# Zeroing of the relational-sum PSUM banks moved from TensorE to ScalarE, and in-degree counting laid out over 96 partitions

A Trainium2 kernel in raw Bass, reviewed for correctness before it was run.

## The reference

~~~python
import numpy as np
import jax
import jax.numpy as jnp
def _softmax(x, axis=-1):
    return jax.nn.softmax(x, axis=axis)
def _gelu(x):
    return jax.nn.gelu(x, approximate=True)
def _silu(x):
    return jax.nn.silu(x)
def _sigmoid(x):
    return jax.nn.sigmoid(x)
def _layernorm(x, axis=-1, eps=1e-05):
    m = jnp.mean(x, axis=axis, keepdims=True)
    v = jnp.var(x, axis=axis, keepdims=True)
    return (x - m) / jnp.sqrt(v + eps)
def _scatter_add(tgt, idx, src, axis=0):
    return tgt.at[idx].add(src)
def _segment_sum(src, seg, n):
    return jax.ops.segment_sum(src, seg, n)
kernel_name = 'mk_gnn_resnorm_d2_gnn_r8_9bbbae'
def setup_inputs(seed: int=0):
    np.random.seed(seed)
    _w = jnp.asarray
    def _rec_inputs():
        import jax
        import jax.numpy as jnp
        _gk = jax.random.key(seed)
        x = -0.0003713 + 1 * jax.random.normal(jax.random.fold_in(_gk, 1), (12500, 128), jnp.float32)
        _s = jax.random.randint(jax.random.fold_in(_gk, 2), (100000,), 0, 12500, jnp.int32)
        _d = jax.random.randint(jax.random.fold_in(_gk, 3), (100000,), 0, 12500, jnp.int32)
        _loop = jnp.arange(12500, dtype=jnp.int32)
        src = jnp.concatenate([_s, _d, _loop])
        dst = jnp.concatenate([_d, _s, _loop])
        _o = jnp.argsort(dst, stable=True)
        src = src[_o]
        dst = dst[_o]
        edge_type_8 = jax.random.randint(jax.random.fold_in(_gk, 13), (212500,), 0, 8, jnp.int32)
        return (x, src, dst, edge_type_8)
    x, src, dst, edge_type_8 = _rec_inputs()
    def _L0_gnn_setup():
        import jax, jax.numpy as jnp
        import numpy as np
        N_ENT = 12500
        def _rgcn_layer(x, W, SW, b, src, dst, rel):
            xt = jnp.einsum('nd,rde->rne', x, W)
            msg = xt[rel, src]
            agg = jax.ops.segment_sum(msg, dst, num_segments=x.shape[0])
            return jax.nn.relu(agg + x @ SW + b)
        key = jax.random.key(seed)
        ks = jax.random.split(key, 8)
        d, R, E = (128, 8, 75000)
        scale = 1.0 / np.sqrt(d)
        return {'entity_emb': jax.random.normal(ks[0], (N_ENT, d), dtype=jnp.float32), 'w1': jax.random.normal(ks[1], (R, d, d), dtype=jnp.float32) * scale, 'sl1': jax.random.normal(ks[2], (d, d), dtype=jnp.float32) * scale, 'b1': jnp.zeros((d,), dtype=jnp.float32), 'w2': jax.random.normal(ks[3], (R, d, d), dtype=jnp.float32) * scale, 'sl2': jax.random.normal(ks[4], (d, d), dtype=jnp.float32) * scale, 'b2': jnp.zeros((d,), dtype=jnp.float32), 'edge_index': jax.random.randint(ks[5], (2, E), 0, N_ENT, dtype=jnp.int64), 'edge_type': jax.random.randint(ks[6], (E,), 0, R, dtype=jnp.int64)}
    _L0_gnn_all = _L0_gnn_setup()
    _L0_gnn_in = {k: v for k, v in _L0_gnn_all.items() if k in ('w1', 'sl1', 'b1', 'w2', 'sl2', 'b2')}
    del _L0_gnn_all
    def _L1_gnn_setup():
        import jax, jax.numpy as jnp
        import numpy as np
        N_NODES = 12500
        N_EDGES = 400000
        D_IN = 128
        D_HID = 128
        D_OUT = 128
        key = jax.random.key(seed)
        ks = jax.random.split(key, 7)
        x = jax.random.normal(ks[0], (N_NODES, D_IN), dtype=jnp.float32)
        src = jax.random.randint(ks[1], (N_EDGES,), 0, N_NODES, dtype=jnp.int32)
        dst = jax.random.randint(ks[2], (N_EDGES,), 0, N_NODES, dtype=jnp.int32)
        W1 = jax.random.normal(ks[3], (D_IN, D_HID), dtype=jnp.float32) * D_IN ** (-0.5)
        b1 = jax.random.normal(ks[4], (D_HID,), dtype=jnp.float32) * 0.01
        W2 = jax.random.normal(ks[5], (D_HID, D_OUT), dtype=jnp.float32) * D_HID ** (-0.5)
        b2 = jax.random.normal(ks[6], (D_OUT,), dtype=jnp.float32) * 0.01
        return {'x': x, 'src': src, 'dst': dst, 'W1': W1, 'b1': b1, 'W2': W2, 'b2': b2}
    _L1_gnn_all = _L1_gnn_setup()
    _L1_gnn_in = {k: v for k, v in _L1_gnn_all.items() if k in ('W1', 'b1', 'W2', 'b2')}
    del _L1_gnn_all
    return {'x': x, 'src': src, 'dst': dst, 'edge_type_8': edge_type_8, 'L0_gnn_w1': _L0_gnn_in['w1'], 'L0_gnn_sl1': _L0_gnn_in['sl1'], 'L0_gnn_b1': _L0_gnn_in['b1'], 'L0_gnn_w2': _L0_gnn_in['w2'], 'L0_gnn_sl2': _L0_gnn_in['sl2'], 'L0_gnn_b2': _L0_gnn_in['b2'], 'L1_gnn_W1': _L1_gnn_in['W1'], 'L1_gnn_b1': _L1_gnn_in['b1'], 'L1_gnn_W2': _L1_gnn_in['W2'], 'L1_gnn_b2': _L1_gnn_in['b2']}
def reference(x, src, dst, edge_type_8, L0_gnn_w1, L0_gnn_sl1, L0_gnn_b1, L0_gnn_w2, L0_gnn_sl2, L0_gnn_b2, L1_gnn_W1, L1_gnn_b1, L1_gnn_W2, L1_gnn_b2):
    import jax
    import jax.numpy as jnp
    def _L0_gnn_ref(entity_emb, w1, sl1, b1, w2, sl2, b2, edge_index, edge_type):
        import jax, jax.numpy as jnp
        import numpy as np
        N_ENT = 12500
        def _rgcn_layer(x, W, SW, b, src, dst, rel):
            xt = jnp.einsum('nd,rde->rne', x, W)
            msg = xt[rel, src]
            agg = jax.ops.segment_sum(msg, dst, num_segments=x.shape[0])
            return jax.nn.relu(agg + x @ SW + b)
        src, dst = (edge_index[0], edge_index[1])
        x = _rgcn_layer(entity_emb, w1, sl1, b1, src, dst, edge_type)
        x = _rgcn_layer(x, w2, sl2, b2, src, dst, edge_type)
        return x
    def _L1_gnn_ref(x, src, dst, W1, b1, W2, b2):
        import jax, jax.numpy as jnp
        import numpy as np
        N_NODES = 12500
        N_EDGES = 400000
        D_IN = 128
        D_HID = 128
        D_OUT = 128
        N = x.shape[0]
        deg = jax.ops.segment_sum(jnp.ones_like(dst, dtype=jnp.float32), dst, num_segments=N)
        d_invsqrt = jnp.maximum(deg, 1.0) ** (-0.5)
        d_invsqrt = d_invsqrt[:, None]
        feat = jax.nn.relu(x @ W1 + b1)
        h = feat * d_invsqrt
        agg = jax.ops.segment_sum(h[src], dst, num_segments=N)
        feat = feat - agg * d_invsqrt
        return feat @ W2 + b2
    edge_index = jnp.stack([src, dst])
    x = _layernorm(x + _L0_gnn_ref(x, L0_gnn_w1, L0_gnn_sl1, L0_gnn_b1, L0_gnn_w2, L0_gnn_sl2, L0_gnn_b2, edge_index, edge_type_8), axis=-1)
    x = _layernorm(x + _L1_gnn_ref(x, src, dst, L1_gnn_W1, L1_gnn_b1, L1_gnn_W2, L1_gnn_b2), axis=-1)
    return x
_drawn_inputs = setup_inputs
def setup_inputs(seed=0):
    import zlib
    import numpy as np
    out = dict(_drawn_inputs(seed))
    spreads = {'L0_gnn_b1': (0.0, 0.1), 'L0_gnn_b2': (0.0, 0.8)}
    factors = {'L1_gnn_b1': 8.0, 'L1_gnn_b2': 5.92}
    for name, (base, spread) in spreads.items():
        noise = np.random.default_rng([zlib.crc32(name.encode()), seed]).standard_normal(out[name].shape)
        drawn = base * np.exp(spread * noise) if base else spread * noise
        out[name] = jnp.asarray(drawn.astype(out[name].dtype))
    for name, factor in factors.items():
        out[name] = (out[name] * factor).astype(out[name].dtype)
    return out
~~~

## The kernel before

This version passed the check below.

Parts that the change does not touch are left out, as marked.

~~~python
import concourse.bass as bass
from concourse import mybir
from contextlib import ExitStack
F32 = mybir.dt.float32
I32 = mybir.dt.int32
BF16 = mybir.dt.bfloat16
U8 = mybir.dt.uint8
ALU = mybir.AluOpType
ACT = mybir.ActivationFunctionType
AX = mybir.AxisListType
P = 128
D = 128
N = 12500
E = 212500
NREL = 8
EPS = 1e-5
KG = 7
GN = 64
TN = 16
TK = TN * NREL
RING = 8
PAIR = 2
PR = RING // PAIR
PT = PAIR * KG
BUFS = 2
UN = RING * KG
TB = 119
NTB = 14
NT = TB * NTB
NG = NT // KG
IT = NG // RING
TILES = -(-E // P)
class Part:
    def __init__(self, at, tiles):
        self.at, self.tiles, self.groups = at, tiles, len(tiles)
        self.pairs = range(at, at + len(tiles) // PAIR)
    def of(self, h):
        return self.tiles[h - self.at * PAIR]
FULL = Part(0, [KG] * RING)
LEFT = Part(0, [min(KG, TILES - g * KG) for g in range(IT * RING, NG)])
LEFT_PARTS = [Part(0, LEFT.tiles[:PAIR]), Part(1, LEFT.tiles[PAIR:])]
ENDS = len(LEFT.pairs)
NGP = NG // PAIR
OFFS = 16
assert NT % KG == 0 and min(LEFT.tiles) > 0 and NG % PAIR == 0 and RING % PAIR == 0 and PR % BUFS == 0
assert LEFT.groups % PAIR == 0 and BUFS < ENDS < PR and PAIR == BUFS and PT <= OFFS
CH = 436
CB = 4
CP = CH // CB
LASTN = 256
LASTB = LASTN // P
HEAD = N - LASTN
LAG = 2
NCH = IT - LAG + 2
WIDE = HEAD - (NCH - 2) * CH
WIDEP = WIDE // CB
BANK = 512
NB = (NCH - 1) * CB + LASTB
NPAD = -(-N // P) * P
ACC = NPAD + GN
assert CH == CP * CB and CP <= WIDEP <= P and WIDE == WIDEP * CB and LASTN == LASTB * P
NODE_BITS = 5
NODES = 1 << NODE_BITS
COLS = GN // NODES + 1
SPOTS = COLS * NODES
DEG_COLS = NPAD // NODES
assert NPAD % NODES == 0
DEG_PARTS = 4
DEG_ROWS = DEG_COLS // DEG_PARTS
assert DEG_COLS % DEG_PARTS == 0 and DEG_ROWS <= P
SETS = 2
IOTA_BANK = 3
EARLY = [0, PT, PT + KG]
TURN = PR - 1
assert IT % SETS == 1 and PR == 4
assert LEFT_PARTS[1].at + len(LEFT_PARTS[1].pairs) == TURN and max(EARLY) <= PT + KG
class Chain:
    def __init__(self, eng, sem, base):
        self.eng, self.sem, self.base, self.n = eng, sem, base, 0
    def then(self, ins):
        ins.then_inc(self.sem, 1)
        self.n += 1
        self.eng.wait_ge(self.sem, self.base + self.n)
def gate(eng, passed):
    eng.sem_inc(passed, 1)
def bc_last(ap, n):
    return ap.unsqueeze(len(ap.shape)).broadcast_to([*ap.shape, n])
def build(nc, x, src, dst, rel, w1, sl1, b1, w2, sl2, b2, gw1, gb1, gw2, gb2, out):
    with ExitStack() as top:
        def sb(name, shape, dt=F32):
            return top.enter_context(nc.sbuf_tensor(name, shape, dt))
        def scratch(name, *shape):
            return nc.dram_tensor(name, shape, F32, kind="Internal").ap()
        x1_d, part_d, h_d = (scratch(n, N, D) for n in ("x1_d", "part_d", "h_d"))
        dinv_d = scratch("dinv_d", NPAD)
        c = Shared()
        c.W = [sb("w1s", [P, NREL, D]), sb("w2s", [P, NREL, D])]
        c.SL = [sb("sl1s", [P, D]), sb("sl2s", [P, D])]
        c.B = [sb("b1s", [P, 1]), sb("b2s", [P, 1])]
        c.GW = [sb("gw1s", [P, D]), sb("gw2s", [P, D])]
        c.GB = [sb("gb1s", [P, 1]), sb("gb2s", [P, D])]
        c.ident = sb("ident", [P, P])
        c.zeros_bf = sb("zeros_bf", [P, P], BF16)
        c.zeros = c.zeros_bf[:, 0:1].broadcast_to([P, BANK])
        c.one_bf = sb("one_bf", [P, 1], BF16)
        c.eps = sb("eps", [P, 1])
        c.src_i = sb("src_i", [P, NT + UN], I32)
        c.rows = sb("rows", [P, UN, D])
        c.idx = sb("idx", [P, SETS * UN], I32)
        c.node = sb("node", [P, NT])
        c.relf = sb("relf", [P, NT])
        c.lo_b = sb("lo_b", [P, NT])
        c.glo = sb("glo", [P, NG])
        c.key = sb("key", [P, NT])
        c.gs = sb("gs", [P, NG])
        c.off_i = sb("off_i", [1, NGP, OFFS], I32)
        c.gs_i = sb("gs_i", [1, RING + NG], I32)
        c.gs8 = sb("gs8", [1, NG])
        c.step_t, c.step_g, c.carry = sb("step_t", [P, 1]), sb("step_g", [P, 1]), sb("carry", [P, 1])
        c.found = sb("found", [NODES, DEG_COLS + COLS])
        c.deg = sb("deg", [DEG_ROWS, DEG_PARTS, NODES])
        c.dinv = sb("dinv", [P, NB])
        c.acc = sb("acc", [P, ACC])
        c.rounds_i = sb("rounds_i", [1, 2], I32)
        c.top = top
        c.passed = top.enter_context(nc.semaphore("passed"))
        c.over = top.enter_context(nc.semaphore("over"))
        c.psum = [top.enter_context(nc.psum_tensor(f"bank{i}", [P, BANK], F32)) for i in range(8)]
        c.iota = c.psum[IOTA_BANK][:, 0:TK]
        loads = [(c.W[0], w1.rearrange("r i o -> i r o")), (c.W[1], w2.rearrange("r i o -> i r o")),
                 (c.SL[0], sl1), (c.SL[1], sl2), (c.GW[0], gw1), (c.GW[1], gw2),
                 (c.B[0], b1.rearrange("(p a) -> p a", a=1)), (c.B[1], b2.rearrange("(p a) -> p a", a=1)),
                 (c.GB[0], gb1.rearrange("(p a) -> p a", a=1)), (c.GB[1], gb2.partition_broadcast(P))]
        c.early = early = Early(nc, top, c)
        last = Gathers(nc, top, c, "r3", h_d, 1, 2, 1, None)
        second = Gathers(nc, top, c, "r2", x1_d, 0, 1, PAIR, last)
        first = Gathers(nc, top, c, "r1", x, 0, 0, PAIR, second)
        with ExitStack() as ctx:
            prologue = Prologue(nc, ctx, c, early, Blocks(nc, ctx), (dst, src, rel), loads)
            tail = Tail1(nc, ctx, c, x, x1_d)
            one = relational_sum(nc, ctx, c, "r1", first, c.W[0], tail, prologue, None)
        with ExitStack() as ctx:
            tail = Tail2(nc, ctx, c, x, x1_d, part_d, h_d, dinv_d)
# ... lines 144 to 178 left out
class Blocks:
    def __init__(self, nc, ctx):
        def sb(name, shape, dt=F32):
            return ctx.enter_context(nc.sbuf_tensor(f"b_{name}", shape, dt))
        self.spot = sb("spot", [P, NT])
        self.gs_low, self.gs_block, self.gb_i = sb("gs_low", [P, NG], I32), sb("gs_block", [P, NG]), sb("gb_i", [1, NG], I32)
class Early:
    BATCH = CB
    def __init__(self, nc, top, c):
        def sb(name, shape, dt=F32):
            return top.enter_context(nc.sbuf_tensor(f"e_{name}", shape, dt))
# ... lines 190 to 192 left out
        self.chunk_in, self.spread, self.hot, self.found, self.fixed = (
            top.enter_context(nc.semaphore(f"e_{n}")) for n in ("chunk_in", "spread", "hot", "found", "fixed"))
# ... lines 195 to 199 left out
    def prepare(self, dve, ch):
        ch.then(dve.tensor_copy(self.src[:, :], self.c.src_i[:, 0:max(EARLY)]))
        ch.then(dve.tensor_scalar(self.kept[:, :], self.src[:, :], float(HEAD), None, ALU.is_lt))
        ch.then(dve.tensor_scalar(self.idx[:, :], self.src[:, :], float(HEAD - 1), None, ALU.min))
    def of(self, g):
        tiles = range(EARLY[g.turns])
        return [tiles[t:t + self.BATCH] for t in tiles[::self.BATCH]], sum(-(-n // self.BATCH) for n in EARLY[:g.turns])
# ... lines 207 to 209 left out
    def pe(self, pe, g):
        batches, before = self.of(g)
        def spread(b):
            if b >= 2:
                pe.wait_ge(self.hot, before + b - 1)
            for j, t in enumerate(batches[b]):
                mm = pe.matmul(self.spread_ps[b % 2][:, j * P:(j + 1) * P], self.src[:, t:t + 1].broadcast_to([P, P]),
                               self.c.ident[:, :], start=True, stop=True)
            mm.then_inc(self.spread, 1)
        for b in range(2):
            spread(b)
        pe.wait_ge(self.chunk_in, 16 * g.turns)
        for b, tiles in enumerate(batches):
# ... lines 223 to 225 left out
            for j in range(len(tiles)):
                for a in range(LASTB):
                    mm = pe.matmul(self.found_ps[b % 2][:, j * P:(j + 1) * P], self.hots[b % 2][:, a, j * P:(j + 1) * P],
                                   self.chunk[:, a, :], start=(a == 0), stop=(a == LASTB - 1))
            mm.then_inc(self.found, 1)
            if b + 2 < len(batches):
                spread(b + 2)
        pe.wait_ge(self.fixed, before + len(batches))
    def dve(self, dve, g):
        batches, before = self.of(g)
        def hot(b):
            n = len(batches[b]) * P
            dve.wait_ge(self.spread, before + b + 1)
            if b >= 2:
                dve.wait_ge(self.found, before + b - 1)
            for a in range(LASTB):
                ins = dve.tensor_scalar(self.hots[b % 2][:, a, 0:n], self.spread_ps[b % 2][:, 0:n],
                                        self.node[:, a:a + 1], None, ALU.is_equal)
            ins.then_inc(self.hot, 1)
        for b in range(2):
            hot(b)
        for b, tiles in enumerate(batches):
            dve.wait_ge(self.found, before + b + 1)
            for j, t in enumerate(tiles):
                if t % KG == 0 or j == 0:
                    dve.wait_ge(g.landed[t // KG], KG * 16)
                row = self.c.rows[:, g.place(t), :]
                ins = dve.scalar_tensor_tensor(row, row, self.kept[:, t:t + 1], self.found_ps[b % 2][:, j * P:(j + 1) * P],
                                               ALU.mult, ALU.add)
            ins.then_inc(self.fixed, 1)
            if b + 2 < len(batches):
                hot(b + 2)
    def zero(self, act, g, zeroed):
        batches, before = self.of(g)
        zero(act, self.c, self.c.acc[:, self.used:]).then_inc(zeroed, 1)
        act.wait_ge(self.fixed, before + len(batches))
        zero(act, self.c, self.c.acc[:, 0:self.used]).then_inc(zeroed, 1)
class Prologue:
    def __init__(self, nc, ctx, c, early, blocks, edges, loads):
        def sb(name, shape, dt=F32):
            return ctx.enter_context(nc.sbuf_tensor(f"p_{name}", shape, dt))
        def sem(name):
            return c.top.enter_context(nc.semaphore(f"p_{name}"))
# ... lines 269 to 288 left out
    CONSTS = 10
    BANKS = -(-NTB // 4)
    DST, SRC, REL = range(3)
    EARLY_BANK = 7
    def load_edges(self, eng, a):
# ... lines 294 to 300 left out
        eng.dma_start(r[full - before:full - before + 1, NTB - 1, 0:E - full * P],
                      of[full * P:E].rearrange("(p e) -> p e", p=1)).then_inc(done, 16)
    def sync(self, sync):
        sync.dma_start(self.early_i[:, :], self.edges[self.SRC][0:UN * P].rearrange("(p e) -> p e", e=P)
# ... lines 305 to 308 left out
        for to, of in self.loads:
            sync.dma_start(to[:], of).then_inc(self.weights_in, 16)
        sync.wait_ge(self.ready, 1)
    def pool(self, pool):
        c = self.c
        pool.memset(c.ident[:, :], 0.0).then_inc(self.ident, 1)
        pool.wait_ge(self.ident, 1)
        pool.affine_select(out=c.ident[:, :], in_=c.ident[:, :], compare_op=ALU.not_equal, fill=1.0, base=0,
                           pattern=[[-1, P]], channel_multiplier=1).then_inc(self.ident, 1)
        pool.iota(self.due[:, :], [[CH, IT]], base=-(LAG - 1) * CH, channel_multiplier=0,
                  allow_small_or_imprecise_dtypes=True).then_inc(self.consts, 1)
        pool.iota(self.early.node[:, :], [[1, LASTB]], base=HEAD, channel_multiplier=LASTB,
                  allow_small_or_imprecise_dtypes=True).then_inc(self.consts, 1)
        pool.iota(self.iota_sb[:, :], [[1, TK]], base=0, channel_multiplier=0,
                  allow_small_or_imprecise_dtypes=True).then_inc(self.iota_in, 1)
    def bank(self, m, half):
        return self.c.psum[4 * half + m], min(4, NTB - 4 * m)
    def pe(self, pe, idx_ready):
        c = self.c
        pe.wait_ge(self.ident, 2)
        pe.wait_ge(self.dve_cast, 1)
        pe.transpose(c.psum[self.EARLY_BANK][:, 0:UN], self.early_f[:, :], c.ident[0:UN, 0:UN]
                     ).then_inc(self.early_turned, 1)
        def edges(a, half, m):
            bank, n = self.bank(m, half)
            for j in range(n):
                mm = pe.transpose(bank[:, j * TB:(j + 1) * TB], self.rawf[a][:, 4 * m + j, :], c.ident[0:TB, 0:TB])
            mm.then_inc(self.turned, 1)
        def bounds(of, parts, half, m):
            bank, n = self.bank(m, half)
            for j in range(n):
                mm = pe.matmul(bank[0:parts, j * TB:(j + 1) * TB],
                               of[:, 4 * m + j:4 * m + j + 1].broadcast_to([TB, parts]), c.ident[0:TB, 0:TB],
                               start=True, stop=True)
            mm.then_inc(self.turned, 1)
        banks = range(self.BANKS)
        pe.wait_ge(self.dve_cast, 2)
# ... lines 346 to 364 left out
        pe.wait_ge(self.lo_hi_rel_out, 3 * self.BANKS)
        pe.transpose(c.psum[6][0:1, 0:TB], self.widest[:, 0:1], c.ident[0:TB, 0:TB]).then_inc(self.turned, 1)
        pe.wait_ge(self.ready, 1)
    def place(self, eng_copy, to, half, m):
        bank, n = self.bank(m, half)
        return eng_copy(to[:, 4 * m * TB:(4 * m + n) * TB], bank[:, 0:n * TB])
    def act(self, act):
# ... lines 372 to 384 left out
        act.wait_ge(self.consts, self.CONSTS)
        zero(act, c, c.found[:, :]).then_inc(self.zeroed, 1)
        act.wait_ge(self.tiles, 2)
        zero(act, c, c.acc[:, :]).then_inc(self.zeroed, 1)
        act.wait_ge(self.ready, 1)
    def dve(self, dve, t, g):
# ... lines 391 to 395 left out
        dve.wait_ge(self.early_turned, 1)
        dve.tensor_copy(c.idx[:, 0:UN], c.psum[self.EARLY_BANK][:, 0:UN]).then_inc(g.idx_ready, PR)
        for ap, value in ((c.zeros_bf[:, :], 0.0), (c.one_bf[:, :], 1.0), (c.eps[:, :], EPS),
                          (c.src_i[:, NT:], 0), (c.gs_i[:, 0:RING], 0),
# ... lines 400 to 466 left out
def by_group(a):
    return a[:, :].rearrange("p (g k) -> p g k", k=KG)
def zero(act, c, ap):
    return act.copy(ap, c.zeros_bf[0:ap.shape[0], 0:1].broadcast_to([*ap.shape]))
def window_columns(dve, c, ch, gs, start, t2):
# ... lines 472 to 515 left out
FAR = 1048576.0
# ... lines 517 to 547 left out
class Gathers:
    def __init__(self, nc, top, c, tag, table, which, turns, incs, then):
        def sem(name):
            return top.enter_context(nc.semaphore(f"{tag}_{name}"))
# ... lines 552 to 574 left out
    def put(self, act, p, i):
        at = (i & 1) * UN + p * PT
        act.copy(self.c.idx[:, bass.ds(at, PT)], self.c.src_i[:, bass.ds(i * UN + p * PT, PT)]).then_inc(self.idx_ready, 1)
    def take(self, act, p, q, i):
        act.wait_ge(self.idx_ready, (q * (IT + 1) + i - 1) * PR + p + 1)
# ... lines 580 to 602 left out
    def run(self, pool, ready, stored):
        def iteration(q, i, part, set_of, skip=0, first=False):
            at = set_of * UN
            for p in part.pairs:
# ... lines 607 to 648 left out
    def wait_rows(self, pe, part, h, i, k):
        tiles, half = part.of(h), halves(part, h)
        if k == 0:
            pe.wait_ge(self.landed[h], (i * KG + half) * 16)
        elif k == half:
            pe.wait_ge(self.landed[RING + h % PAIR], (tiles - half) * 16)
def relational_sum(nc, ctx, c, tag, g, W, tail, prologue, early):
    def sb(name, shape, dt=F32):
        return ctx.enter_context(nc.sbuf_tensor(f"{tag}_{name}", shape, dt))
    def sem(name):
        return c.top.enter_context(nc.semaphore(f"{tag}_{name}"))
    most, summed = g.most, g.summed
    S = sb("S", [P, BUFS, PT, TK])
    agg = sb("agg", [P, RING, GN, NREL])
    t = [S[:, :, :, :].rearrange("p b k n -> p (b k n)")[:, 0:NT],
           agg[:, :, :, :].rearrange("p h n r -> p (h n r)")[:, 0:NT]]
    counts = prologue is not None
    hot = sb("hot", [P, BUFS, PT, SPOTS], BF16) if counts else None
    placed = sb("placed", [P, BUFS, PAIR, SPOTS], BF16) if counts else None
    hot_ready = sem("hot_ready")
    agg_out = sem("agg_out")
    mixed = sem("mixed")
    added = sem("added")
    cleaned = sem("cleaned")
    counted = sem("counted")
    tallied = sem("tallied")
    steps, table_steps = sem("steps"), sem("table_steps")
    zeroed, zeros = prologue.zeroed if prologue else sem("zeroed"), 2
    agg_ps, mix_ps, cnt_ps = c.psum[0:2], c.psum[2], c.psum[5][0:NODES, 0:PAIR * COLS]
    NIT = 1 + IT + ENDS
    blocks = prologue and prologue.blocks
    def sync(sync):
        g.begin(sync)
        if prologue:
            prologue.sync(sync)
        else:
            early.sync(sync, g)
        tail.start_sync(sync)
        chunks_by(sync, c, g, tail, rounds_of(sync, c, 0, most))
        sync.sem_inc(c.over, 1)
    def scalar(act):
        g.begin(act)
        if prologue:
            prologue.act(act)
        tail.start_act(act)
        if early:
            early.zero(act, g, zeroed)
        rounds = rounds_of(act, c, 0, most)
        with act.Fori(0, rounds) as q:
            act.wait_ge(hot_ready, q * NGP + 1)
            act.wait_ge(mixed, q * NIT + 1)
            gate(act, c.passed)
            zero(act, c, agg[:, :, :, :].rearrange("p h n r -> p (h n r)")).then_inc(cleaned, 1)
            def take_out(n, groups):
                for h in groups:
                    act.wait_ge(summed, n + (h + 1 + RING))
                    act.copy(agg[:, h, :, :], agg_ps[h % BUFS][:, :].rearrange("p (n r) -> p n r", r=NREL)
                             ).then_inc(agg_out, 1)
            def full(i, ch):
                n = act.snap(q * NG + i * RING)
                for p in range(PR):
                    g.take(act, p, q, i + 1)
                act.wait_ge(mixed, q * NIT + i + 2)
                take_out(n, range(2 * PAIR))
                if ch is not None:
                    tail.act_root(act, ch)
                take_out(n, range(2 * PAIR, RING))
            def left(part):
                if part is not None:
                    act.wait_ge(mixed, q * NIT + (IT + 2))
                    take_out(act.snap(q * NG + IT * RING), range(part.at * PAIR, part.at * PAIR + part.groups))
            by_pass(act, q, full, left, nothing, tail.act_root)
            g.again(act, q)
        g.hand_over(act, rounds)
    def gpsimd(pool):
        if prologue:
            prologue.pool(pool)
        g.run(pool, prologue and prologue.ready, tail.stored)
    def tensor(pe):
# ... lines 728 to 736 left out
        with pe.Fori(0, rounds) as q:
# ... lines 738 to 740 left out
            gate(pe, c.passed)
            def mix(j, n, first, groups):
                pe.wait_ge(agg_out, n + BUFS)
                pe.wait_ge(added, q * NIT + j + 1)
                for r in range(NREL):
                    mm = pe.matmul(mix_ps[:, 0:groups * GN], W[:, r, :], agg[:, first:first + groups, :, r],
                                   start=(r == 0), stop=(r == NREL - 1))
                mm.then_inc(mixed, 1)
            def pair(i, part, n, np, p, between=None):
                pb = p % BUFS
                _, offs = nc.values_load_multi_w_load_instructions(
                    c.off_i[0:1, bass.ds(i * PR + p, 1), :], engines=bass.OrderedEngineSet([pe.engine]),
                    min_val=0, max_val=(GN - TN) * NREL, skip_runtime_bounds_check_because="clamped on the chip")
                for j in range(PAIR):
                    h = p * PAIR + j
                    if j == 1 and between is not None:
                        between()
                    pe.wait_ge(agg_out, n + (h + 1))
                    pe.matmul(agg_ps[j][:, :], c.zeros_bf[:, :], c.zeros, start=True, stop=False,
                              skip_group_check=True)
                    if j == 0:
                        pe.wait_ge(hot_ready, np + (p + 1))
                        if counts:
                            pe.wait_ge(tallied, np + (p + 1))
                            for of in range(PAIR):
                                for b in range(COLS):
                                    at = of * COLS + b
                                    mm = pe.matmul(cnt_ps[:, at:at + 1],
                                                   placed[:, pb, of, b * NODES:(b + 1) * NODES], c.one_bf[:, :],
                                                   start=True, stop=True)
                            mm.then_inc(counted, 1)
                    tiles = part.of(h)
                    for k in range(tiles):
                        g.wait_rows(pe, part, h, i, k)
                        mm = pe.matmul(agg_ps[j][:, bass.ds(offs[j * KG + k], TK)], c.rows[:, g.place(h * KG + k), :],
                                       S[:, pb, j * KG + k, :], start=False, stop=(k == tiles - 1),
                                       skip_group_check=True)
                    mm.then_inc(summed, 1)
            def full(i, ch):
                n, np = pe.snap(q * NG + i * RING), pe.snap(q * NGP + i * PR)
                if ch is not None:
                    tail.pe_a(pe, ch)
                pair(i, FULL, n, np, 0)
                if ch is not None:
                    tail.pe_b(pe, ch)
                mix(i, n, 0, RING)
                pair(i, FULL, n, np, 1)
                if ch is not None:
                    tail.pe_c(pe, ch)
                pair(i, FULL, n, np, 2)
                if ch is not None:
                    tail.pe_d(pe, ch)
                    pair(i, FULL, n, np, 3, lambda: tail.pe_e(pe, ch))
                    tail.pe_f(pe, ch)
                else:
                    pair(i, FULL, n, np, 3)
            def left(part):
                n, np = pe.snap(q * NG + IT * RING), pe.snap(q * NGP + IT * PR)
                if part is None:
                    mix(IT, n, 0, RING)
                else:
                    for p in part.pairs:
                        pair(IT, part, n, np, p)
                        mix(IT + 1 + p, n + (p + 1) * PAIR, p * PAIR, PAIR)
            by_pass(pe, q, full, left, tail.pe_early, tail.pe_late)
    def vector(dve):
        g.begin(dve)
        dve.sem_inc(added, 1)
        dve.sem_inc(agg_out, BUFS)
        dve.sem_inc(tallied, 1)
        if prologue:
            prologue.dve(dve, t, g)
        tail.start_dve(dve)
        if early:
            early.dve(dve, g)
        rounds = rounds_of(dve, c, 0, most)
        with dve.If(rounds > 1):
            dve.memset(c.step_t[:, :], 0.0).then_inc(table_steps, 1)
            dve.memset(c.step_g[:, :], 0.0).then_inc(table_steps, 1)
            dve.wait_ge(table_steps, 2)
            gate(dve, c.passed)
        dve.end_ifs()
        def one_hot(p, q, i, ch):
            b = p % BUFS
            at = bass.ds(i * UN + p * PT, PT)
            dve.wait_ge(summed, g.pairs_summed(q, i, p - BUFS + PR))
            if counts:
                ch.then(dve.tensor_tensor(hot[:, b, :, :], spots.unsqueeze(1).broadcast_to([P, PT, SPOTS]),
                                          bc_last(blocks.spot[:, at], SPOTS), ALU.is_equal))
                with nc.allow_low_precision("counts of at most KG"):
                    dve.tensor_reduce(placed[:, b, :, :], hot[:, b, :, :].rearrange("p (j k) n -> p j n k", k=KG), AX.X,
                                      ALU.add)
            dve.tensor_tensor(S[:, b, :, :], c.iota[:, :].unsqueeze(1).broadcast_to([P, PT, TK]),
# ... lines 834 to 844 left out
        with dve.Fori(0, rounds) as q:
# ... lines 846 to 850 left out
            for p in range(BUFS):
                one_hot(p, q, 0, ch)
            dve.wait_ge(zeroed, zeros)
            gate(dve, c.passed)
            def load(table, at, n, most):
                _, values = nc.values_load_multi_w_load_instructions(
                    table[0:1, bass.ds(at, n)], engines=bass.OrderedEngineSet([dve.engine]),
                    min_val=0, max_val=most, skip_runtime_bounds_check_because="clamped on the chip")
                return values
            def add(j, starts, ch):
                dve.wait_ge(mixed, q * NIT + j + 2)
                for w, start in enumerate(starts):
                    window = c.acc[:, bass.ds(start, GN)]
                    ins = dve.tensor_tensor(window, window, mix_ps[:, w * GN:(w + 1) * GN], ALU.add)
                    if w < len(starts) - 1:
                        ch.then(ins)
                ins.then_inc(added, 1)
                dve.wait_ge(added, q * NIT + j + 2)
            def pair(i, part, np, p, blocks_at, ch):
                if counts:
                    first = (p - part.at) * PAIR
                    dve.wait_ge(counted, np + (p + 1))
                    for j in range(PAIR):
                        window = c.found[:, bass.ds(blocks_at[first + j], COLS)]
                        ins = dve.tensor_tensor(window, window, cnt_ps[:, j * COLS:(j + 1) * COLS], ALU.add)
                        if j < PAIR - 1:
                            ch.then(ins)
                    ins.then_inc(tallied, 1)
                if ahead(part, p):
                    one_hot((p + BUFS) % PR, q, i + (p + BUFS) // PR, ch)
            def full(i, chunk):
                np = dve.snap(q * NGP + i * PR)
                ch = Chain(dve, steps, q * round_steps + (i * part_steps(FULL) + first_steps))
                blocks_at = load(blocks.gb_i, i * RING, RING, DEG_COLS) if counts else None
                if chunk is not None:
                    tail.dve_a(dve, chunk)
                pair(i, FULL, np, 0, blocks_at, ch)
                add(i, load(c.gs_i, i * RING, RING, NPAD), ch)
                if chunk is not None:
                    tail.dve_b(dve, chunk)
                pair(i, FULL, np, 1, blocks_at, ch)
                if chunk is not None:
                    tail.dve_c(dve, chunk)
                pair(i, FULL, np, 2, blocks_at, ch)
                if chunk is not None:
                    tail.dve_e(dve, chunk)
# ... lines 897 to 922 left out
def plain_sum(nc, ctx, c, g, tail, early):
    tag = "r3"
    def sb(name, shape, dt=F32):
        return ctx.enter_context(nc.sbuf_tensor(f"{tag}_{name}", shape, dt))
    def sem(name):
        return c.top.enter_context(nc.semaphore(f"{tag}_{name}"))
    most, summed = g.most, g.summed
    S = sb("S", [P, BUFS, PT, GN])
# ... lines 931 to 953 left out
    def tensor(pe):
# ... lines 955 to 958 left out
        with pe.Fori(0, rounds) as q:
            pe.wait_ge(g.cleared, q + 1)
            gate(pe, c.passed)
            def pair(i, part, np, p):
# ... lines 963 to 965 left out
                for j in range(PAIR):
                    h = p * PAIR + j
                    tiles = part.of(h)
                    for k in range(tiles):
                        g.wait_rows(pe, part, h, i, k)
                        mm = pe.matmul(sum_ps[b][:, j * GN:(j + 1) * GN], c.rows[:, g.place(h * KG + k), :],
                                       S[:, b, j * KG + k, :], start=(k == 0), stop=(k == tiles - 1))
                mm.then_inc(summed, 1)
            def full(i, ch):
                np = pe.snap(q * NGP + i * PR)
# ... lines 976 to 985 left out
    def vector(dve):
# ... lines 987 to 993 left out
        def one_hot(p, q, i):
            dve.wait_ge(summed, g.pairs_summed(q, i, p - BUFS + PR))
            dve.tensor_tensor(
                S[:, p % BUFS, :, :], c.iota[:, 0:GN].unsqueeze(1).broadcast_to([P, PT, GN]),
                bc_last(c.key[:, bass.ds(i * UN + p * PT, PT)], GN), ALU.is_equal).then_inc(hot_ready, 1)
        per_table = 4
        with dve.Fori(0, rounds) as q:
# ... lines 1001 to 1015 left out
            def pair(i, part, np, p, starts, ch):
                dve.wait_ge(summed, np + (p + 1 + PR))
                for j, start in enumerate(starts):
                    window = c.acc[:, bass.ds(start, GN)]
                    ins = dve.tensor_tensor(window, window, sum_ps[p % BUFS][:, j * GN:(j + 1) * GN], ALU.add)
                    if j < PAIR - 1:
                        ch.then(ins)
                ins.then_inc(added, 1)
                dve.wait_ge(added, np + (p + 1 + BUFS))
                if part is FULL or p + BUFS < ENDS:
                    one_hot((p + BUFS) % PR, q, i + (p + BUFS) // PR)
# ... lines 1027 to 1083 left out
def every(ch, a):
    return slice(a, a + ch.b * (ch.p - 1) + 1, ch.b)
def turn_rows(pe, ch, to, of, ident):
    for a in range(ch.b):
        mm = pe.transpose(to[:, every(ch, a)], of[0:ch.p, a, :], ident[0:ch.p, 0:ch.p])
    return mm
def turn_nodes(pe, ch, to, of, ident):
    for a in range(ch.b):
        mm = pe.transpose(to[0:ch.p, a * P:(a + 1) * P], of[:, every(ch, a)], ident[:, :])
    return mm
def turn_within(pe, ch, to, of, ident):
    for a in range(ch.b):
        mm = pe.transpose(to[:, a * ch.p:(a + 1) * ch.p], of[0:ch.p, a, :], ident[0:ch.p, 0:ch.p])
    return mm
class Sets:
# ... lines 1099 to 1106 left out
    def sb(self, name, shape):
        return self.ctx.enter_context(self.nc.sbuf_tensor(f"{self.tag}_{name}", shape, F32))
    def sem(self, name):
        return self.c.top.enter_context(self.nc.semaphore(f"{self.tag}_{name}"))
    def sems(self, name):
        return [self.sem(f"{name}{s}") for s in range(2)]
class Tail1:
# ... lines 1114 to 1140 left out
    def pe_a(self, pe, ch):
        pe.wait_ge(self.x_in[ch.s], rows_in(ch))
        turn_rows(pe, ch, self.PT[ch.s], self.xr[ch.s], self.c.ident).then_inc(self.x_turned, 1)
    def pe_b(self, pe, ch):
        pe.wait_ge(self.xT_done, ch.m + 1)
        pe.matmul(self.PS[ch.s][:, 0:ch.n], self.c.SL[0][:, :], self.xT[ch.s][:, 0:ch.n], start=True, stop=True
                  ).then_inc(self.selfed, 1)
    def pe_c(self, pe, ch):
        pe.wait_ge(self.pre_done, ch.m + 1)
        pe.wait_ge(self.y_done, ch.free)
        turn_nodes(pe, ch, self.PO[ch.s], self.pre[ch.s], self.c.ident).then_inc(self.y_turned, 1)
    def pe_d(self, pe, ch):
        pass
# ... lines 1154 to 1189 left out
class Tail2:
# ... lines 1191 to 1242 left out
    def pe_a(self, pe, ch):
        pe.wait_ge(self.x1_in[ch.s], rows_in(ch))
        turn_rows(pe, ch, self.PT[ch.s], self.x1r[ch.s], self.c.ident).then_inc(self.x_turned, 1)
    def pe_b(self, pe, ch):
        pe.wait_ge(self.xT_done, ch.m + 1)
        pe.matmul(self.PS[ch.s][:, 0:ch.n], self.c.SL[1][:, :], self.xT[ch.s][:, 0:ch.n], start=True, stop=True
                  ).then_inc(self.selfed, 1)
    def pe_c(self, pe, ch):
        pe.wait_ge(self.pre_done, ch.m + 1)
        pe.wait_ge(self.p_done, ch.free)
        turn_nodes(pe, ch, self.PO[ch.s], self.pre[ch.s], self.c.ident).then_inc(self.yzf_turned, 1)
    def pe_d(self, pe, ch):
        pe.wait_ge(self.z_done, ch.m + 1)
        turn_within(pe, ch, self.PZ[ch.s], self.zr[ch.s], self.c.ident).then_inc(self.yzf_turned, 1)
    def pe_e(self, pe, ch):
        pe.wait_ge(self.zf_copied, ch.m * 2 + 1)
        pe.matmul(self.PF[ch.s][:, 0:ch.n], self.c.GW[0][:, :], self.zT[ch.s][:, 0:ch.n], start=True, stop=True
                  ).then_inc(self.fv_mm, 1)
    def pe_f(self, pe, ch):
        c = self.c
        pe.wait_ge(self.zf_copied, ch.m * 2 + 2)
        for a in range(ch.b):
            mm = pe.transpose(self.PH[ch.s][0:ch.p, a * P:(a + 1) * P], self.fT[ch.s][:, a * ch.p:(a + 1) * ch.p],
                              c.ident[:, :])
        mm.then_inc(self.yzf_turned, 1)
        for a in range(ch.b):
            mm = pe.matmul(self.PV[ch.s][0:ch.p, a * D:(a + 1) * D], self.fT[ch.s][:, a * ch.p:(a + 1) * ch.p],
                           c.GW[1][:, :], start=True, stop=True)
        mm.then_inc(self.fv_mm, 1)
    def pe_early(self, pe, ch):
        self.pe_a(pe, ch)
        self.pe_b(pe, ch)
    def pe_late(self, pe, ch):
        self.pe_c(pe, ch)
        self.pe_d(pe, ch)
        self.pe_e(pe, ch)
        self.pe_f(pe, ch)
    def act_root(self, act, ch):
        act.wait_ge(self.var_done, ch.m + 1)
        act.activation(self.sd[ch.s][0:ch.p, :, :], self.mv[ch.s][0:ch.p, :, 1:2], ACT.Sqrt,
                       bias=self.c.eps[0:ch.p, 0:1]).then_inc(self.sd_done, 1)
    def start_pe(self, pe):
        c = self.c
        for b in range(DEG_PARTS):
            mm = pe.transpose(self.PD[:, b * NODES:(b + 1) * NODES], c.found[:, b * DEG_ROWS:(b + 1) * DEG_ROWS],
                              c.ident[0:NODES, 0:NODES])
        mm.then_inc(self.degs_turned, 1)
    def start_act(self, act):
        act.wait_ge(self.degs, 1)
        act.activation(self.c.deg[:, :, :], self.c.deg[:, :, :], ACT.Sqrt).then_inc(self.roots, 1)
    def start_dve(self, dve):
        dve.sem_inc(self.p_done, 1)
        dve.wait_ge(self.degs_turned, 1)
        dve.tensor_scalar(self.c.deg[:, :, :], self.PD.rearrange("p (b i) -> p b i", i=NODES), 1.0, None, ALU.max
                          ).then_inc(self.degs, 1)
        dve.wait_ge(self.roots, 1)
        dve.reciprocal(self.c.deg[:, :, :], self.c.deg[:, :, :]).then_inc(self.degs, 1)
    def dve_a(self, dve, ch):
        dve.wait_ge(self.x_turned, ch.m + 2)
        dve.tensor_copy(self.xT[ch.s][:, 0:ch.n], self.PT[ch.s][:, 0:ch.n]).then_inc(self.xT_done, 1)
    def dve_b(self, dve, ch):
        c = self.c
        dve.wait_ge(self.selfed, ch.m + 1)
        dve.scalar_tensor_tensor(self.pre[ch.s][:, 0:ch.n], self.PS[ch.s][:, 0:ch.n], c.B[1][:, 0:1], c.acc[:, ch.cols],
                                 ALU.add, ALU.add).then_inc(self.pre_done, 1)
    def dve_c(self, dve, ch):
        c, p = self.c, slice(0, ch.p)
        dve.wait_ge(self.yzf_turned, ch.m * 3 + 1)
        dve.wait_ge(self.x_in[ch.s], rows_in(ch))
# ... lines 1312 to 1345 left out
class Tail3:
# ... lines 1347 to 1371 left out
    def pe_c(self, pe, ch):
# ... lines 1373 to 1375 left out
        for a in range(ch.b):
            mm = pe.matmul(self.PV[ch.s][0:ch.p, a * D:(a + 1) * D], self.aT[ch.s][:, every(ch, a)], c.GW[1][:, :],
                           start=True, stop=True)
        mm.then_inc(self.v_mm, 1)
    def act_root(self, act, ch):
        act.wait_ge(self.var_done, ch.m + 1)
# ... lines 1382 to 1422 left out
_INS = ['x', 'src', 'dst', 'edge_type_8', 'L0_gnn_w1', 'L0_gnn_sl1', 'L0_gnn_b1', 'L0_gnn_w2', 'L0_gnn_sl2',
        'L0_gnn_b2', 'L1_gnn_W1', 'L1_gnn_b1', 'L1_gnn_W2', 'L1_gnn_b2']
def kernel(**inputs):
# ... lines 1426 to 1431 left out
    for name in _INS:
        a = _np.ascontiguousarray(inputs[name])
        arrays[f"in_{name}_dram"] = a
        args.append(nc.dram_tensor(f"in_{name}_dram", a.shape, _mybir.dt.from_np(a.dtype), kind="ExternalInput").ap())
    o = nc.dram_tensor("out_0_dram", (N, D), _mybir.dt.float32, kind="ExternalOutput").ap()
# ... lines 1437 to 1440 left out
~~~

## The change

The change takes work off TensorE in the relational pass. The zero matmul that opened each group's accumulation is replaced by a ScalarE zero of the bank after its evacuation, with a new `taken` semaphore between copy and zero. Degree counts now need one matmul per group instead of three, giving 96 spots on 96 partitions and one column of `found` per group. `Tail2.start_pe` then folds the three 32-partition blocks, shifted by one column each, into the degree table with accumulating identity matmuls.

~~~diff
--- before.py
+++ after.py
@@ -100,9 +100,8 @@
         c.GW = [sb("gw1s", [P, D]), sb("gw2s", [P, D])]
         c.GB = [sb("gb1s", [P, 1]), sb("gb2s", [P, D])]
         c.ident = sb("ident", [P, P])
         c.zeros_bf = sb("zeros_bf", [P, P], BF16)
-        c.zeros = c.zeros_bf[:, 0:1].broadcast_to([P, BANK])
         c.one_bf = sb("one_bf", [P, 1], BF16)
         c.eps = sb("eps", [P, 1])
         c.src_i = sb("src_i", [P, NT + UN], I32)
         c.rows = sb("rows", [P, UN, D])
@@ -116,9 +115,9 @@
         c.off_i = sb("off_i", [1, NGP, OFFS], I32)
         c.gs_i = sb("gs_i", [1, RING + NG], I32)
         c.gs8 = sb("gs8", [1, NG])
         c.step_t, c.step_g, c.carry = sb("step_t", [P, 1]), sb("step_g", [P, 1]), sb("carry", [P, 1])
-        c.found = sb("found", [NODES, DEG_COLS + COLS])
+        c.found = sb("found", [SPOTS, DEG_COLS + COLS])
         c.deg = sb("deg", [DEG_ROWS, DEG_PARTS, NODES])
         c.dinv = sb("dinv", [P, NB])
         c.acc = sb("acc", [P, ACC])
         c.rounds_i = sb("rounds_i", [1, 2], I32)
@@ -666,16 +665,17 @@
     hot = sb("hot", [P, BUFS, PT, SPOTS], BF16) if counts else None
     placed = sb("placed", [P, BUFS, PAIR, SPOTS], BF16) if counts else None
     hot_ready = sem("hot_ready")
     agg_out = sem("agg_out")
+    taken = sem("taken")
     mixed = sem("mixed")
     added = sem("added")
     cleaned = sem("cleaned")
     counted = sem("counted")
     tallied = sem("tallied")
     steps, table_steps = sem("steps"), sem("table_steps")
     zeroed, zeros = prologue.zeroed if prologue else sem("zeroed"), 2
-    agg_ps, mix_ps, cnt_ps = c.psum[0:2], c.psum[2], c.psum[5][0:NODES, 0:PAIR * COLS]
+    agg_ps, mix_ps, cnt_ps = c.psum[0:2], c.psum[2], c.psum[5][0:SPOTS, 0:PAIR]
     NIT = 1 + IT + ENDS
     blocks = prologue and prologue.blocks
     def sync(sync):
         g.begin(sync)
@@ -692,8 +692,10 @@
             prologue.act(act)
         tail.start_act(act)
         if early:
             early.zero(act, g, zeroed)
+        for b in range(BUFS):
+            zero(act, c, agg_ps[b][:, :]).then_inc(agg_out, 1)
         rounds = rounds_of(act, c, 0, most)
         with act.Fori(0, rounds) as q:
             act.wait_ge(hot_ready, q * NGP + 1)
             act.wait_ge(mixed, q * NIT + 1)
@@ -702,9 +704,11 @@
             def take_out(n, groups):
                 for h in groups:
                     act.wait_ge(summed, n + (h + 1 + RING))
                     act.copy(agg[:, h, :, :], agg_ps[h % BUFS][:, :].rearrange("p (n r) -> p n r", r=NREL)
-                             ).then_inc(agg_out, 1)
+                             ).then_inc(taken, 1)
+                    act.wait_ge(taken, n + (h + 1))
+                    zero(act, c, agg_ps[h % BUFS][:, :]).then_inc(agg_out, 1)
             def full(i, ch):
                 n = act.snap(q * NG + i * RING)
                 for p in range(PR):
                     g.take(act, p, q, i + 1)
@@ -755,20 +759,15 @@
                     h = p * PAIR + j
                     if j == 1 and between is not None:
                         between()
                     pe.wait_ge(agg_out, n + (h + 1))
-                    pe.matmul(agg_ps[j][:, :], c.zeros_bf[:, :], c.zeros, start=True, stop=False,
-                              skip_group_check=True)
                     if j == 0:
                         pe.wait_ge(hot_ready, np + (p + 1))
                         if counts:
                             pe.wait_ge(tallied, np + (p + 1))
                             for of in range(PAIR):
-                                for b in range(COLS):
-                                    at = of * COLS + b
-                                    mm = pe.matmul(cnt_ps[:, at:at + 1],
-                                                   placed[:, pb, of, b * NODES:(b + 1) * NODES], c.one_bf[:, :],
-                                                   start=True, stop=True)
+                                mm = pe.matmul(cnt_ps[:, of:of + 1], placed[:, pb, of, :], c.one_bf[:, :],
+                                               start=True, stop=True)
                             mm.then_inc(counted, 1)
                     tiles = part.of(h)
                     for k in range(tiles):
                         g.wait_rows(pe, part, h, i, k)
@@ -805,9 +804,8 @@
             by_pass(pe, q, full, left, tail.pe_early, tail.pe_late)
     def vector(dve):
         g.begin(dve)
         dve.sem_inc(added, 1)
-        dve.sem_inc(agg_out, BUFS)
         dve.sem_inc(tallied, 1)
         if prologue:
             prologue.dve(dve, t, g)
         tail.start_dve(dve)
@@ -870,10 +868,10 @@
                 if counts:
                     first = (p - part.at) * PAIR
                     dve.wait_ge(counted, np + (p + 1))
                     for j in range(PAIR):
-                        window = c.found[:, bass.ds(blocks_at[first + j], COLS)]
-                        ins = dve.tensor_tensor(window, window, cnt_ps[:, j * COLS:(j + 1) * COLS], ALU.add)
+                        window = c.found[:, bass.ds(blocks_at[first + j] + (COLS - 1), 1)]
+                        ins = dve.tensor_tensor(window, window, cnt_ps[:, j:j + 1], ALU.add)
                         if j < PAIR - 1:
                             ch.then(ins)
                     ins.then_inc(tallied, 1)
                 if ahead(part, p):
@@ -1283,10 +1281,13 @@
                        bias=self.c.eps[0:ch.p, 0:1]).then_inc(self.sd_done, 1)
     def start_pe(self, pe):
         c = self.c
         for b in range(DEG_PARTS):
-            mm = pe.transpose(self.PD[:, b * NODES:(b + 1) * NODES], c.found[:, b * DEG_ROWS:(b + 1) * DEG_ROWS],
-                              c.ident[0:NODES, 0:NODES])
+            for o in range(COLS):
+                of = slice(o * NODES, (o + 1) * NODES)
+                at = b * DEG_ROWS + COLS - 1 - o
+                mm = pe.matmul(self.PD[:, b * NODES:(b + 1) * NODES], c.found[of, at:at + DEG_ROWS], c.ident[of, of],
+                               start=(o == 0), stop=(o == COLS - 1))
         mm.then_inc(self.degs_turned, 1)
     def start_act(self, act):
         act.wait_ge(self.degs, 1)
         act.activation(self.c.deg[:, :, :], self.c.deg[:, :, :], ACT.Sqrt).then_inc(self.roots, 1)
~~~

## The check

The check is the build for the chip, then a run in the instruction-level simulator with its race detector on. The run must end, and the outputs must be finite and agree with the reference within bounds. The ways it can end:

A. it passes
B. a data race: two accesses to the same memory (SBUF, PSUM or DRAM) that nothing orders, a PSUM bank conflict among them
C. a semaphore race: a wait that different increments can meet, or an increment or clear that is not ordered with a wait and can change what the wait sees
D. deadlock or hang: instructions wait on each other for ever, whether the build finds the cycle, the simulator stops, or the run times out
E. NaN or inf turns up in an output or on the way
F. wrong values: finite, but they differ from the reference by more than the check allows
G. a read of memory that was never written or still holds another tile's data, or an access out of bounds
H. the build refuses the kernel: no space, an operand or instruction that the hardware rules do not allow, or a check of the builder such as low-precision accumulation
I. the chip stops the program with an error

## The review, before the run

**agg banks, data.** The group's matmuls now all have `start=False`. The Trainium skill's PSUM page says a matmul without the first flag adds where the written bit is set and overwrites where it is clear. On a bank of zeros both give the same sum, whatever bits the prologue left. `zero(act, c, agg_ps[b][:, :])` covers all 512 columns and 128 partitions, so columns outside every `TK` window read 0, not NaN. `skip_group_check=True` is still on the remaining matmuls.

**agg banks, counts.** ScalarE gives `agg_out` two increments up front, replacing `dve.sem_inc(agg_out, BUFS)`, then one per group. For group h, TensorE waits for `n + (h + 1)`. That is 2 initial zeros plus the zeros of groups up to h-2, exactly the last user of that bank. `mix` waits for `n + BUFS`, so every earlier copy and zero is done. Only ScalarE increments `agg_out` now.

`taken` rises once per copy. With IT=29 it reaches 232 over the full trips and 238 with the six left groups, matching `n + (h + 1)` with n = q*NG + i*RING.

**Copy, then zero, on one engine.** `act.wait_ge(taken, n + (h + 1))` stands between them. The zero carries the `agg_out` increment after that wait, so the copy into `agg` is also ordered before `mix`.

**First zero against older users of banks 0 and 1.** In r1 it follows `act.wait_ge(self.ready, 1)`, the gate TensorE itself used before writing these banks. In r2 it follows the wait for `degs` and `early.zero`'s wait for `fixed`, so `PD` and Early's banks have been read by then. The last zeros of r1 are observed by TensorE in its last `mix`.

**Deadlock.** ScalarE's new wait is on its own copy. Pair 1 needs the take-out of group 0, which needs `mix(i)`, issued before pair 1. No cycle appears.

**Counting.** COLS=3, SPOTS=96, DEG_COLS=392, and `found` is [96, 395]. `placed[:, pb, of, :]` is [128, 96] against `one_bf` [128, 1], giving [96, 1] in `cnt_ps[:, of:of+1]`. The DVE index is at most 392+2=394, inside 395.

Partition 32o+i, column block+2 holds the count for block+o, node i. The fold reads block B at column B+2-o. `at` runs from 0 (b=0, o=2) to 296 (b=3, o=0), ending at 394. Columns 0 and 1 are never added to but are zeroed, since `zero` takes `ap.shape[0]`, now 96. Counts are small integers, so fp32 is exact.

`tallied` and `counted` keep one increment per pair, and the `Chain` steps are unchanged. TensorE's `tallied` wait and DVE's `counted` wait still order reuse of `cnt_ps` and `found`.

**Build.** Operands start at partitions 0, 32 and 64, with `found[of, ...]` and `ident[of, of]` on the same rows. M=98, N=32, K=32. `found` costs no more bytes per partition. There is one more semaphore per relational pass. No visible line still uses the deleted `c.zeros`.

**Least trusted place.** This is the fold in `start_pe`. Its three matmuls sit in row tiles 0, 32 and 64 and accumulate into one `PD` region with no wait between them. The TensorE page says LDWEIGHTS for another row group overlaps and such matmuls run concurrently. The PSUM page says writes from different row tiles of one tiling mode into one bank and quadrant collide on silicon, at 4 or more fp32 columns; here there are 32. The old transposes used row tile 0 only.

On the chip this is a real hazard. Whether the check sees it depends on whether its race detector treats row tiles as concurrent, or takes TensorE's program order as ordering. Matmuls start and end in program order, and simulated values come out right, so it more likely goes unseen.

Chances: A 56, B 27, C 2, D 2, E 1, F 4, G 2, H 5, I 1.

Forecast: A.

## The result

The version failed with a data race.

~~~text
PsumBankConflict: PSUM bank conflict (core 0): PE WRITE(bank7) and the earlier PE WRITE(bank7) both use PSUM bank 7, partitions 0-31, and nothing orders them: the earlier instruction is PE instruction #2493 and engine PE is only synchronized with PE instructions through #2492. PSUM collision: two Tensor Engine matmuls from different row tiles (stationary operands at SBUF partitions 0 and 32, tiling mode 32x128) write the same PSUM bank quadrant (partitions 0-97 and 0-97) without ordering. The PE array runs different row tiles of one tiling mode concurrently; on trn2 this is NRT error 1004 (PSUM_COLLISION) at 4 or more fp32 columns per matmul and silently wrong sums at 1-2 columns. Order the two with a semaphore wait, or put them on different banks. (neuron-cc's scheduler fences such pairs, in a pass concourse does not run; Tile serializes the accesses to each PSUM bank.)
Prior Instruction I-8047 :  PE Matmult out=[dt.float32@bank7_set+256:[[512, 98], [1, 32]]] in=[dt.float32@ident_set:[[128, 32], [1, 32]], dt.float32@found_set+2:[[395, 32], [1, 98]]] start_tensor_calc=True stop_tensor_calc=False tile_size=(32, 128) tile_position=(0, 0) 
Current Instruction I-8048 :  PE Matmult out=[dt.float32@bank7_set+256:[[512, 98], [1, 32]]] in=[dt.float32@ident_set+4128:[[128, 32], [1, 32]], dt.float32@found_set+12641:[[395, 32], [1, 98]]] start_tensor_calc=False stop_tensor_calc=False tile_size=(32, 128) tile_position=(32, 0) 
~~~

## The repair

A later version passed the same check. Against the failing version:

~~~diff
--- before.py
+++ after.py
@@ -1277,22 +1277,21 @@
         self.pe_f(pe, ch)
     def act_root(self, act, ch):
         act.wait_ge(self.var_done, ch.m + 1)
         act.activation(self.sd[ch.s][0:ch.p, :, :], self.mv[ch.s][0:ch.p, :, 1:2], ACT.Sqrt,
                        bias=self.c.eps[0:ch.p, 0:1]).then_inc(self.sd_done, 1)
     def start_pe(self, pe):
         c = self.c
         for b in range(DEG_PARTS):
             for o in range(COLS):
-                of = slice(o * NODES, (o + 1) * NODES)
                 at = b * DEG_ROWS + COLS - 1 - o
-                mm = pe.matmul(self.PD[:, b * NODES:(b + 1) * NODES], c.found[of, at:at + DEG_ROWS], c.ident[of, of],
-                               start=(o == 0), stop=(o == COLS - 1))
+                mm = pe.matmul(self.PD[:, b * NODES:(b + 1) * NODES], c.found[:, at:at + DEG_ROWS],
+                               c.ident[0:SPOTS, o * NODES:(o + 1) * NODES], start=(o == 0), stop=(o == COLS - 1))
         mm.then_inc(self.degs_turned, 1)
     def start_act(self, act):
         act.wait_ge(self.degs, 1)
         act.activation(self.c.deg[:, :, :], self.c.deg[:, :, :], ACT.Sqrt).then_inc(self.roots, 1)
     def start_dve(self, dve):
         dve.sem_inc(self.p_done, 1)
         dve.wait_ge(self.degs_turned, 1)
         dve.tensor_scalar(self.c.deg[:, :, :], self.PD.rearrange("p (b i) -> p b i", i=NODES), 1.0, None, ALU.max
                           ).then_inc(self.degs, 1)
~~~

## Why

**The lines at fault.** They are in the fold in `Tail2.start_pe`:

`mm = pe.matmul(self.PD[:, b * NODES:(b + 1) * NODES], c.found[of, at:at + DEG_ROWS], c.ident[of, of],`

with `of = slice(o * NODES, (o + 1) * NODES)`. For o = 0, 1, 2 the operands start at SBUF partitions 0, 32 and 64 with a contraction of 32 rows. The row position of a matmul in the PE array follows the partition where its operands start. So the three matmuls sit in three row tiles, and all three write the same `PD` columns.

**The pair the tool names.** The operands in the message identify it.
- The prior instruction reads `found_set+2` and `ident_set`. With b=0, o=0, `at` is 0 + 3 - 1 - 0 = 2, on rows from 0.
- The current one reads `found_set+12641`. A row of `found` has 392 + 3 = 395 elements, and 32 * 395 + 1 = 12641. That is b=0, o=1 with `at` = 1.
- `ident_set+4128` is 32 * 128 + 32, the start of `ident[32:64, 32:64]`.
- Both write `bank7_set+256`, 98 partitions by 32 columns.

They are the first two matmuls of the fold. The message gives tile positions (0, 0) and (32, 0) with tile size (32, 128).

**Why nothing orders them.** No wait stands inside either loop. The only increment, `mm.then_inc(self.degs_turned, 1)`, comes after all twelve matmuls and is consumed by the vector engine. The message says PE is synchronized with its own instructions only through #2492, and the prior matmul is #2493. Different row tiles may run at once, so PE program order does not keep their writes apart. `start`/`stop` accumulation does not order them either: it says add or overwrite, not when.

By the code, the row tiles run 0, 32, 64, 0, 32, 64 and so on through one bank. So all eleven neighbouring pairs have the same shape. The tool stopped at the first.

**The repair.** Two operand changes do the work:
- the stationary operand becomes `c.found[:, at:at + DEG_ROWS]`, all 96 rows from partition 0;
- the moving operand becomes `c.ident[0:SPOTS, o * NODES:(o + 1) * NODES]`, also from partition 0.

Every matmul now starts at row 0, so no two lie in different row tiles. This removes the concurrency itself, so it is a cure and does not merely silence the check.

The result is unchanged. The output at [m, i] is the sum over k of `found[k, at + m] * ident[k, 32 * o + i]`, which is `found[32 * o + i, at + m]`. The rows of the other blocks are multiplied by zero. They are finite, because `zero(act, c, c.found[:, :])` fills all 96 rows before the counts are added. Removing the `of = slice(...)` line only follows from this.

**What has nothing to do with it.** The repair keeps ScalarE's zeroing of `agg_ps`, the `taken` semaphore, the removal of the zero matmul, the one-column `cnt_ps` matmuls and the `+ (COLS - 1)` index. The later version passed with them. The values of `at` and the accumulation flags are also kept.

**Not settled.** No run shows what values the failing version would have produced. A semaphore wait on PE between consecutive fold matmuls, which the message itself suggests, would also order them (not run).

## On a chip

It would do harm on a chip: the Trainium skill's page "PSUM — Partial Sum Buffer" reports as measured that two TensorE writes from different row tiles of one tiling mode into one bank and quadrant raise error 1004 at four or more fp32 columns per matmul, and each matmul here writes 32. This rests on that page and on the tool message, which says the same; this kernel was not run on a chip.

## The review in hindsight

The review found the exact place and mechanism: "Its three matmuls sit in row tiles 0, 32 and 64 and accumulate into one `PD` region with no wait between them." It called this a real hazard on the chip and then forecast A, with 27 for B.

The step that went wrong is "Matmuls start and end in program order, and simulated values come out right, so it more likely goes unseen." It took issue order as something a race detector would accept as ordering. Issue order on one engine does not make writes from concurrent row tiles exclusive, and the PSUM page it had just used leaves that synchronisation to software. Correct simulated values say nothing about what a race detector reports.

The code offered one more sign before any run. The kernel that passed gave no evidence that the detector tolerates such pairs. Its `Tail2.start_pe` used `c.ident[0:NODES, 0:NODES]` for every transpose, and every other visible matmul or transpose operand starts at partition 0. The fold was the first visible use of nonzero row tiles, so earlier passes could not vouch for it.

The remaining checks, on the `agg_out` and `taken` counts, the `found` indices and the zeroing, agree with the later version passing with those parts unchanged.

## What to carry to other kernels

When a matmul's operands are sliced at partitions other than 0, write down its row tile and the PSUM bank and quadrant it writes. Two matmuls in different row tiles of one tiling mode that write one bank and quadrant need a wait or an explicit drain between them, or separate banks or quadrants, or to be moved to one row tile, even when they are consecutive on TensorE and belong to one accumulation group. One way to pick out a block of rows with every matmul starting at row 0 is to contract over all rows from partition 0 and select the block with columns of an identity; check then that the unselected rows have been written and are finite, and that no other matmul writes the same bank and quadrant from another row tile without a wait.
